# A change to a kernel

A Trainium2 kernel in raw Bass. Each change is traced through the code before it is run; then its result is given, and at the end why.

## The kernel

This version passes the check below. Lines that stand in the diff are not repeated here, as marked.

~~~python
from contextlib import ExitStack
import concourse.bass as bass
from concourse import mybir
F32 = mybir.dt.float32
I32 = mybir.dt.int32
ALU = mybir.AluOpType
ACT = mybir.ActivationFunctionType
P = 128
QUARTERS = 4
ROWS = P // QUARTERS
def tri(j):
    return j * (j + 1) // 2
def dlrm_tower(nc, dense, ids, tables, W_top1, b_top1, W_top2, b_top2, W_top3, W1, b1, W2, b2, out):
    BATCH, ND = dense.shape
    NF = ids.shape[1]
    K = tables[0].shape[1]
    H = W1.shape[0]
    H1, H2 = W_top2.shape
    BLOCKS = BATCH // P
    assert H == P and K == P // QUARTERS and BATCH % P == 0 and H1 % P == 0 and H2 % P == 0
    M1, M2 = H1 // P, H2 // P
    HALF = NF // 2
    assert NF == 2 * HALF and tri(HALF) + 1 <= 96
    NP = tri(HALF)
    ALONE = 96
    ROWS_OF = [ALONE, ALONE + HALF]
    NCH = 2
    NL = NF + 1
    WIDE = NL * QUARTERS
    PER = 4
    GROUPS = ROWS // PER
# ... lines 32 to 58 stand in the diff
        def bank(name):
            return ctx.enter_context(nc.psum_tensor(name, [P, 512], F32))
        def sem(name):
            return ctx.enter_context(nc.semaphore(name))
        idx = sb("idx", [P, BLOCKS, NF], I32)
        idx_now = sb("idx_now", [P, NF], I32)
        emb = sb("emb", [P, NF, K])
        embT = sb("embT", [P, ROWS, NF])
        diag = sb("diag", [P, ROWS, NF + 1, QUARTERS])
        pairs = [sb(f"pairs{c}", [P, ROWS, ROWS_OF[c]]) for c in range(NCH)]
        room_t = sb("room_t", [P, NCH, NL, P])
        T = [room_t[:, c, :, :] for c in range(NCH)]
        w2t = room_t[:, :, :, :].rearrange("p c l h -> p (c l) h")[:, 0:NF, :]
        across = sb("across", [P, N_CROSS, P])
# ... lines 73 to 80 stand in the diff
        w12t = sb("w12t", [P, N_SLOTS, P])
        zero = sb("zero", [P, 1])
        one = sb("one", [P, 1])
        top1 = sb("top1", [P, 2, H1])
        top1d = sb("top1d", [ND + 1, H1])
        top2 = sb("top2", [P, M1, H2])
        top3 = sb("top3", [P, M2])
        b2_sb = sb("b2_sb", [P, 1])
        kb2 = sb("kb2", [P, 1])
        bt2 = sb("bt2", [P, M2])
        dense_nat = sb("dense_nat", [P, BLOCKS, ND + 1])
        denseT = sb("denseT", [ND + 1, BLOCKS, P])
        ident = sb("ident", [P, P])
        z = sb("z", [P, 2, P])
        h1 = sb("h1", [P, M1, P])
        h2 = sb("h2", [P, M2, P])
        y = sb("y", [1, P])
        ring = [bank(f"ring{n}") for n in range(RING)]
# ... lines 99 to 105 stand in the diff
        s_w2 = sem("s_w2")
        s_dense = sem("s_dense")
        s_top = sem("s_top")
        s_ident0 = sem("s_ident0")
        s_ident = sem("s_ident")
        s_idx = sem("s_idx")
        s_emb = [sem(f"s_emb{f}") for f in range(NF)]
        s_room = sem("s_room")
        s_set = sem("s_set")
        s_clear = sem("s_clear")
        s_w1f0 = sem("s_w1f0")
        s_w1f = sem("s_w1f")
        s_turned = sem("s_turned")
        s_pairs = sem("s_pairs")
        s_fold = sem("s_fold")
        s_packed = sem("s_packed")
        s_w12t = sem("s_w12t")
        s_kb2 = sem("s_kb2")
        s_diag = sem("s_diag")
        s_dT_ps = sem("s_dT_ps")
        s_dT = sem("s_dT")
        s_w2t_ps = sem("s_w2t_ps")
        s_w2t = sem("s_w2t")
# ... lines 129 to 139 stand in the diff
        s_h2 = sem("s_h2")
        s_y_ps = sem("s_y_ps")
        s_y = sem("s_y")
        s_out = sem("s_out")
        W12_BATCHES = [range(n, min(n + 4, N_SLOTS)) for n in range(0, N_SLOTS, 4)]
        W2_BATCHES = [range(n, min(n + 4, NF)) for n in range(0, NF, 4)]
        NTOP = 7
        block = ctx.enter_context(nc.Block())
        @block.sync
        def _(sp):
            sp.dma_start(idx[:, :, :], ids.rearrange("(q p) f -> p q f", p=P)).then_inc(s_ids, 16)
            sp.dma_start(room_w[0:P // 2, 0:H * NF], W2.rearrange("h i l -> h (i l)")[0:P // 2, :]).then_inc(s_w2, 16)
            sp.dma_start(w1_nat[:, :, :], W1).then_inc(s_w1, 16)
            sp.dma_start(w1f[:, FW - 1:FW], b1.rearrange("(p o) -> p o", o=1)).then_inc(s_w1, 16)
            sp.dma_start(dense_nat[:, :, 0:ND], dense.rearrange("(q p) d -> p q d", p=P)).then_inc(s_dense, 16)
            sp.dma_start(top1[:, :, :], W_top1[0:2 * P, :].rearrange("(c p) n -> p c n", p=P)).then_inc(s_top, 16)
            sp.dma_start(top1d[0:ND, :], W_top1[2 * P:2 * P + ND, :]).then_inc(s_top, 16)
            sp.dma_start(top1d[ND:ND + 1, :], b_top1.rearrange("(o n) -> o n", o=1)).then_inc(s_top, 16)
            sp.dma_start(top2[:, :, :], W_top2.rearrange("(c p) n -> p c n", p=P)).then_inc(s_top, 16)
            sp.dma_start(b2_sb[:, :], b2.rearrange("(p o) -> p o", o=1)).then_inc(s_top, 16)
            with nc.allow_non_contiguous_dma(reason="a few hundred words"):
                sp.dma_start(bt2[:, :], b_top2.rearrange("(c p) -> p c", p=P)).then_inc(s_top, 16)
                sp.dma_start(top3[:, :], W_top3.rearrange("(c p) o -> p (c o)", p=P)).then_inc(s_top, 16)
            with nc.sync.Fori(0, BLOCKS) as b:
                sp.wait_ge(s_y, b + 1)
                sp.dma_start(out[bass.ds(b * P, P), :].rearrange("p o -> o p"), y[:, :]).then_inc(s_out, 16)
            sp.wait_ge(s_out, 16 * BLOCKS)
        @block.gpsimd
        def _(pool):
            nc.gpsimd.memset(ident[:, :], 0.0).then_inc(s_ident0, 1)
# ... lines 170 to 189 stand in the diff
            gathers(0, False)
            with nc.gpsimd.Fori(1, BLOCKS) as b:
                gathers(b, True)
        @block.scalar
        def _(act):
            act.dma_start(room_w[P // 2:P, 0:H * NF], W2.rearrange("h i l -> h (i l)")[P // 2:P, :]).then_inc(s_w2, 16)
            act.wait_ge(s_set, 1)
            nc.scalar.copy(diag[:, :, :, :].rearrange("p r l q -> p (r l q)"),
                           zero[:, 0:1].to_broadcast([P, ROWS * NL * QUARTERS])).then_inc(s_clear, 1)
            act.wait_ge(s_clear, 1)
            for q in range(QUARTERS):
                last = nc.scalar.copy(diag[q * ROWS:(q + 1) * ROWS, :, NF, q],
                                      one[q * ROWS:(q + 1) * ROWS, 0:1].to_broadcast([ROWS, ROWS]))
            last.then_inc(s_clear, 1)
# ... lines 204 to 226 stand in the diff
                    act.wait_ge(s_T_ps, NG * b + n + 1)
                    rows = ROWS_OF[c]
                    src = ring[n % RING][0:rows, 0:PER * WIDE].rearrange("p (r l q) -> p l r q", r=PER, q=QUARTERS)
                    dst = T[c][0:rows, :, g * PER * QUARTERS:(g + 1) * PER * QUARTERS].rearrange(
# ... lines 231 to 263 stand in the diff
                keep_T(b + 1, GROUPS, GROUPS + GROUPS // 2)
                relu2(b)
                keep_T(b + 1, GROUPS + GROUPS // 2, NG)
                keep_y(b, later)
            tail_of(0, False)
            with nc.scalar.Fori(1, BLOCKS - 1) as b:
                tail_of(b)
            keep_z(BLOCKS - 1)
            relu1(BLOCKS - 1)
            relu2(BLOCKS - 1)
            keep_y(BLOCKS - 1)
        @block.vector
# ... lines 276 to 311 stand in the diff
                dve.wait_ge(s_turned, NF * b + f + 1)
                last = nc.vector.tensor_tensor(pairs[c][:, :, tri(j):tri(j + 1)], embT[:, :, f0:f + 1],
# ... lines 314 to 328 stand in the diff
                        if c == 1:
                            nc.vector.tensor_copy(pairs[1][:, :, ALONE:ALONE + HALF], embT[:, :, 0:HALF])
# ... lines 331 to 399 stand in the diff
            join_own(1, 0).then_inc(s_fold, 1)
            dve.wait_ge(s_fold, 2)
# ... lines 402 to 411 stand in the diff
            pe.wait_ge(s_ident, 1)
            pe.wait_ge(s_dense, 16)
            pe.wait_ge(s_set, 2)
            for b in range(BLOCKS):
# ... lines 416 to 442 stand in the diff
                        r = g * PER + i
                        last = nc.tensor.matmul(ring[n % RING][0:ROWS_OF[c], i * WIDE:(i + 1) * WIDE], pairs[c][:, r, :],
                                                diag[:, r, :, :], start=True, stop=True)
                    last.then_inc(s_T_ps, 1)
            def weigh(b):
                o = z_ps[:, P:2 * P]
# ... lines 449 to 457 stand in the diff
                nc.tensor.matmul(o, w12[0:NP, Z1 + 1, :], T[1][0:NP, NF, :], start=False, stop=False)
# ... lines 459 to 484 stand in the diff
            pe.wait_ge(s_clear, 2)
            sums(0, 0, GROUPS, True)
            sums(0, GROUPS, NG, True)
# ... lines 488 to 499 stand in the diff
                sums(b + 1, 0, GROUPS)
                layer1(b, denseT[:, bass.ds(b, 1), :].rearrange("p o n -> p (o n)"))
                sums(b + 1, GROUPS, GROUPS + GROUPS // 2)
                layer2(b)
                sums(b + 1, GROUPS + GROUPS // 2, NG)
                layer3(b)
            weigh(BLOCKS - 1)
            layer1(BLOCKS - 1, denseT[:, BLOCKS - 1, :])
            layer2(BLOCKS - 1)
            layer3(BLOCKS - 1)
def kernel(**inputs):
    import numpy as np
    import concourse.bacc as bacc
    from concourse.bass_utils import run_bass_kernel_spmd as run
    nc = bacc.Bacc("TRN2", target_bir_lowering=False, num_devices=1)
    arrays, aps = {}, {}
    for name, value in inputs.items():
        a = np.ascontiguousarray(value)
        arrays[f"in_{name}"] = a
        aps[name] = nc.dram_tensor(f"in_{name}", a.shape, mybir.dt.from_np(a.dtype), kind="ExternalInput").ap()
    batch, fields = aps["ids"].shape
    out = nc.dram_tensor("out_y", (batch, 1), F32, kind="ExternalOutput").ap()
    dlrm_tower(nc, aps["dense_ctx"], aps["ids"], [aps[f"tbl_{f}"] for f in range(fields)],
               aps["W_top1"], aps["b_top1"], aps["W_top2"], aps["b_top2"], aps["W_top3"],
               aps["L0_rec_W1"], aps["L0_rec_b1"], aps["L0_rec_W2"], aps["L0_rec_b2"], out)
    return run(nc, [arrays], core_ids=[0]).results[0]["out_y"]
~~~

## The check

Each version is built for the chip and then run in the instruction-level simulator with its race detector on. The run must end, and the outputs must be finite and agree with the reference within bounds. A version can fail by a data race, a semaphore race, a deadlock, NaN or inf, wrong values, a read of memory that it has not written, or a refusal by the build. The simulator fills memory that was never written with NaN and refuses most reads of bytes that still belong to an earlier tile.

## Change 1, to the kernel above

~~~diff
--- before.py
+++ after.py
@@ -32,27 +32,33 @@
     NG = NCH * GROUPS
     RING = 4
     assert PER * WIDE <= 512 and NG % RING == 0
-    SHORT, MOVED, OWN0, HOST = 7, 7, 8, 9
-    assert tri(SHORT) <= 32 and tri(MOVED + 1) <= 64 and tri(HOST + 1) <= 64
-    N_OWN = HALF - OWN0
+    SHORT, SPLIT, MOVED, HOST = 7, 7, 8, 9
+    assert tri(SHORT) <= 32 < tri(SPLIT + 1) <= 64 and tri(MOVED + 1) <= 64 and tri(HOST + 1) <= 64
+    MOVES = 5
+    N_OWN = HALF - HOST
     PER_CHUNK = N_OWN + HALF
     Z1 = NCH * PER_CHUNK
     N_CROSS = (HALF - 1) // QUARTERS
     assert N_CROSS * QUARTERS == HALF - 1
     N_SLOTS = Z1 + 2 + N_CROSS
     def own(c, l):
-        return c * PER_CHUNK + l - OWN0
+        return c * PER_CHUNK + l - HOST
     def cross(c, m):
         return c * PER_CHUNK + N_OWN + m
-    STAY = [(own(c, l), c, HALF * c + l, tri(l + 1)) for c in range(NCH) for l in range(OWN0, HALF) if l != HOST] + \
-           [(cross(c, m), c, HALF * (1 - c) + m, NP + 1) for c in range(NCH) for m in range(SHORT, HALF)]
-    MOVE = [(cross(c, m), c, HALF * (1 - c) + m, ALONE + tri(SHORT)) for c in range(NCH) for m in range(SHORT)] + \
+    STAY = [(own(c, l), c, HALF * c + l, tri(l + 1)) for c in range(NCH) for l in range(HOST + 1, HALF)] + \
+           [(cross(c, m), c, HALF * (1 - c) + m, NP + 1) for c in range(NCH) for m in range(SPLIT + 2, HALF)]
+    MOVE = [(cross(c, m), c, HALF * (1 - c) + m, k) for c in range(NCH)
+            for m, k in [(m, ALONE + tri(SHORT)) for m in range(SHORT)] +
+            [(SPLIT, P), (SPLIT + 1, ALONE + tri(SPLIT + 1) - 32)]] + \
            [(own(c, HOST), c, HALF * c + HOST, 64 + tri(MOVED + 1)) for c in range(NCH)]
-    EARLY = 9
-    PARTS = [0, NF // 3, 2 * NF // 3, NF]
+    EARLY = 6
+    FIRST = 5
+    SPREAD_AT = [12, 13, 14, 15, 22, 23, 24, 25]
+    PARTS = [0, HALF, NF]
     CUTS = [0, HALF, NF - 3, NF]
-    LOW = HALF * HALF
-    FW = LOW + (NF - HALF) * NF + 1
+    NCUT = len(CUTS) - 1
+    SAME = HALF * (HALF + 1)
+    FW = SAME + HALF * HALF + 1
     with ExitStack() as ctx:
         def sb(name, shape, dt=F32):
             return ctx.enter_context(nc.sbuf_tensor(name, shape, dt))
@@ -73,8 +79,8 @@
         w1_nat = sb("w1_nat", [P, NF, NF])
         w1f = sb("w1f", [P, FW])
         F = sb("F", [P, NF, FW])
-        FA = F[:, :, 0:LOW].rearrange("p c (a b) -> p c a b", b=HALF)
-        FB = F[:, :, LOW:FW - 1].rearrange("p c (a b) -> p c a b", b=NF)
+        same = F[:, :, 0:SAME].rearrange("p c (r s) -> p c r s", s=HALF + 1)
+        mixed = F[:, :, SAME:FW - 1].rearrange("p c (b a) -> p c b a", a=HALF)
         room_w = sb("room_w", [P, max(N_SLOTS * P, H * NF)])
         w2_nat = room_w[:, 0:H * NF].rearrange("p (i l) -> p i l", l=NF)
         w12 = room_w[:, 0:N_SLOTS * P].rearrange("p (s h) -> p s h", h=P)
@@ -99,7 +105,7 @@
         z_ps = bank("z_ps")
         h1_ps = bank("h1_ps")
         h2_ps = bank("h2_ps")
-        turn_ps = [h1_ps, bank("turn_ps")]
+        turn_ps = [h1_ps, h2_ps, z_ps, bank("turn_ps")]
         y_ps = h2_ps[0:1, M2 * P:(M2 + 1) * P]
         s_ids = sem("s_ids")
         s_w1 = sem("s_w1")
@@ -129,11 +135,13 @@
         s_F_ps = sem("s_F_ps")
         s_F = sem("s_F")
         s_w12_ps = sem("s_w12_ps")
-        s_w12 = sem("s_w12")
+        s_w12 = [sem("s_w12_act"), sem("s_w12_dve")]
         s_T_ps = sem("s_T_ps")
         s_T = sem("s_T")
-        s_z_ps = sem("s_z_ps")
-        s_z = sem("s_z")
+        s_z2_ps = sem("s_z2_ps")
+        s_z1_ps = sem("s_z1_ps")
+        s_z2 = sem("s_z2")
+        s_z1 = sem("s_z1")
         s_h1_ps = sem("s_h1_ps")
         s_h1 = sem("s_h1")
         s_h2_ps = sem("s_h2_ps")
@@ -170,20 +178,12 @@
             pool.wait_ge(s_ident0, 1)
             nc.gpsimd.affine_select(out=ident[:, :], in_=ident[:, :], compare_op=ALU.not_equal, fill=1.0, base=0,
                                     pattern=[[-1, P]], channel_multiplier=1).then_inc(s_ident, 1)
-            pool.wait_ge(s_ids, 16)
             def gathers(b, later):
                 for part in range(len(PARTS) - 1):
-                    f0, f1 = PARTS[part], PARTS[part + 1]
-                    if later:
-                        pool.wait_ge(s_turned, b * NF - NF + f1)
-                        pool.sem_inc(s_room, 1)
-                    ids_now = (idx[:, bass.ds(b, 1), f0:f1].rearrange("p o f -> p (o f)") if later
-                               else idx[:, b, f0:f1])
-                    nc.gpsimd.tensor_copy(idx_now[:, f0:f1], ids_now).then_inc(s_idx, 1)
                     pool.wait_ge(s_idx, b * (len(PARTS) - 1) + part + 1)
                     if later:
                         pool.sem_inc(s_room, 1)
-                    for f in range(f0, f1):
+                    for f in range(PARTS[part], PARTS[part + 1]):
                         nc.gpsimd.indirect_dma_start(emb[:, f, :], None, tables[f],
                                                      bass.IndirectOffsetOnAxis(ap=idx_now[:, f:f + 1], axis=0)
                                                      ).then_inc(s_emb[f], 16)
@@ -204,23 +204,34 @@
             act.wait_ge(s_dT_ps, 1)
             nc.scalar.copy(denseT[:, :, :].rearrange("p b (r q) -> p b q r", q=QUARTERS),
                            h1_ps[0:ND + 1, :].rearrange("p (b q r) -> p b q r", b=BLOCKS, q=QUARTERS)).then_inc(s_dT, 1)
-            for n, batch in enumerate(W2_BATCHES):
+            def keep_w2t(n):
+                batch = W2_BATCHES[n]
                 act.wait_ge(s_w2t_ps, n + 1)
-                nc.scalar.copy(w2t[:, batch[0]:batch[-1] + 1, :],
-                               ring[n % 2][:, 0:len(batch) * P].rearrange("p (l h) -> p l h", h=P)).then_inc(s_w2t, 1)
+                nc.scalar.copy(w2t[:, batch[0]:batch[-1] + 1, :], turn_ps[n % 2 + 1][:, 0:len(batch) * P].rearrange(
+                    "p (l h) -> p l h", h=P)).then_inc(s_w2t, 1)
+            def spread(b, part, q):
+                f0, f1 = CUTS[part], CUTS[part + 1]
+                quarter = slice(q * ROWS, (q + 1) * ROWS)
+                if q == 0:
+                    act.wait_ge(s_turned, NF * b + f1)
+                last = nc.scalar.copy(diag[quarter, :, f0:f1, q], embT[quarter, :, f0:f1])
+                if q == QUARTERS - 1:
+                    last.then_inc(s_diag, 1)
+            keep_w2t(0)
+            keep_w2t(1)
             for c in range(NF):
                 act.wait_ge(s_F_ps, c + 1)
-                nc.scalar.copy(F[:, c, :], ring[2 + c % 2][:, 0:FW]).then_inc(s_F, 1)
+                nc.scalar.copy(F[:, c, :], ring[c % RING][:, 0:FW]).then_inc(s_F, 1)
+                if c % 4 == 3 and c // 4 + 2 < len(W2_BATCHES):
+                    keep_w2t(c // 4 + 2)
+                if c in SPREAD_AT:
+                    part, q = divmod(SPREAD_AT.index(c), QUARTERS)
+                    spread(0, part, q)
+            for part in range(len(SPREAD_AT) // QUARTERS, NCUT):
+                for q in range(QUARTERS):
+                    spread(0, part, q)
             act.wait_ge(s_top, 16 * NTOP)
             nc.scalar.mul(kb2[:, :], b2_sb[:, :], float(K)).then_inc(s_kb2, 1)
-            def spread(b):
-                for part in range(len(CUTS) - 1):
-                    f0, f1 = CUTS[part], CUTS[part + 1]
-                    act.wait_ge(s_turned, NF * b + f1)
-                    for q in range(QUARTERS):
-                        quarter = slice(q * ROWS, (q + 1) * ROWS)
-                        last = nc.scalar.copy(diag[quarter, :, f0:f1, q], embT[quarter, :, f0:f1])
-                    last.then_inc(s_diag, 1)
             def keep_T(b, first, end):
                 for n in range(first, end):
                     c, g = divmod(n, GROUPS)
@@ -231,33 +242,36 @@
                         "p l (r q) -> p l r q", q=QUARTERS)
                     nc.scalar.copy(dst, src).then_inc(s_T, 1)
             def keep_z(b):
-                act.wait_ge(s_z_ps, b + 1)
-                nc.scalar.copy(z[:, 0, :], z_ps[:, 0:P])
-                nc.scalar.activation(z[:, 1, :], z_ps[:, P:2 * P], ACT.Identity, bias=kb2[:, 0:1]).then_inc(s_z, 1)
+                act.wait_ge(s_z2_ps, b + 1)
+                nc.scalar.activation(z[:, 1, :], z_ps[:, P:2 * P], ACT.Identity, bias=kb2[:, 0:1]).then_inc(s_z2, 1)
+                act.wait_ge(s_z1_ps, b + 1)
+                nc.scalar.copy(z[:, 0, :], z_ps[:, 0:P]).then_inc(s_z1, 1)
             def relu1(b):
-                act.wait_ge(s_h1_ps, b + 1)
-                nc.scalar.activation(h1[:, :, :], h1_ps[:, 0:M1 * P].rearrange("p (m n) -> p m n", n=P),
-                                     ACT.Relu).then_inc(s_h1, 1)
+                for m in range(M1):
+                    act.wait_ge(s_h1_ps, M1 * b + m + 1)
+                    nc.scalar.activation(h1[:, m, :], h1_ps[:, m * P:(m + 1) * P], ACT.Relu).then_inc(s_h1, 1)
             def relu2(b):
-                act.wait_ge(s_h2_ps, b + 1)
                 for m in range(M2):
-                    last = nc.scalar.activation(h2[:, m, :], h2_ps[:, m * P:(m + 1) * P], ACT.Relu, bias=bt2[:, m:m + 1])
-                last.then_inc(s_h2, 1)
+                    act.wait_ge(s_h2_ps, M2 * b + m + 1)
+                    nc.scalar.activation(h2[:, m, :], h2_ps[:, m * P:(m + 1) * P], ACT.Relu,
+                                         bias=bt2[:, m:m + 1]).then_inc(s_h2, 1)
             def keep_y(b, later=True):
                 act.wait_ge(s_y_ps, b + 1)
                 if later:
                     act.wait_ge(s_out, 16 * b)
                 nc.scalar.copy(y[:, :].rearrange("p (q r) -> p r q", q=QUARTERS),
                                y_ps.rearrange("p (r q) -> p r q", q=QUARTERS)).then_inc(s_y, 1)
-            spread(0)
             keep_T(0, 0, NG)
-            for n, slots in enumerate(W12_BATCHES):
+            for n in range(0, len(W12_BATCHES), 2):
+                slots = W12_BATCHES[n]
                 act.wait_ge(s_w12_ps, n + 1)
-                nc.scalar.copy(w12[:, slots[0]:slots[-1] + 1, :], turn_ps[n % 2][:, 0:len(slots) * P].rearrange(
-                    "p (s h) -> p s h", h=P)).then_inc(s_w12, 1)
+                nc.scalar.copy(w12[:, slots[0]:slots[-1] + 1, :], turn_ps[n % 4][:, 0:len(slots) * P].rearrange(
+                    "p (s h) -> p s h", h=P)).then_inc(s_w12[0], 1)
             act.wait_ge(s_kb2, 1)
             def tail_of(b, later=True):
-                spread(b + 1)
+                for part in range(NCUT):
+                    for q in range(QUARTERS):
+                        spread(b + 1, part, q)
                 keep_z(b)
                 keep_T(b + 1, 0, GROUPS)
                 relu1(b)
@@ -276,36 +290,23 @@
         def _(dve):
             nc.vector.memset(zero[:, :], 0.0)
             nc.vector.memset(one[:, :], 1.0).then_inc(s_set, 1)
+            dve.wait_ge(s_ids, 16)
+            for part in range(len(PARTS) - 1):
+                fields = slice(PARTS[part], PARTS[part + 1])
+                nc.vector.tensor_copy(idx_now[:, fields], idx[:, 0, fields]).then_inc(s_idx, 1)
             nc.vector.memset(dense_nat[:, :, ND:ND + 1], 1.0)
             nc.vector.memset(across[:, :, :], 0.0)
             for c in range(NCH):
                 nc.vector.memset(pairs[c][:, :, NP:NP + 1], 1.0)
                 nc.vector.memset(pairs[c][:, :, NP + 1:ALONE], 0.0)
             nc.vector.memset(w12t[:, :, :], 0.0).then_inc(s_set, 1)
-            dve.wait_ge(s_w1, 32)
-            low = w1f[:, 0:LOW].rearrange("p (a b) -> p a b", b=HALF)
-            high = w1f[:, LOW:FW - 1].rearrange("p (a b) -> p a b", b=NF)
-            turned = w1_nat[:, :, :].rearrange("p a b -> p b a")
-            nc.vector.tensor_tensor(low, w1_nat[:, 0:HALF, 0:HALF], turned[:, 0:HALF, 0:HALF], ALU.add)
-            nc.vector.tensor_tensor(high, w1_nat[:, HALF:NF, :], turned[:, HALF:NF, :], ALU.add).then_inc(s_w1f0, 1)
-            flat = w1_nat[:, :, :].rearrange("p a b -> p (a b)")
-            dve.wait_ge(s_w1f0, 1)
-            nc.vector.tensor_copy(w1f[:, 0:LOW:HALF + 1], flat[:, 0:HALF * (NF + 1) - NF:NF + 1])
-            nc.vector.tensor_copy(w1f[:, LOW + HALF:FW - 1:NF + 1],
-                                  flat[:, HALF * (NF + 1):NF * NF:NF + 1]).then_inc(s_w1f, 1)
-            dve.wait_ge(s_w1f, 1)
-            dve.wait_ge(s_set, 2)
-            for c, rows in enumerate((low, high)):
-                for j in range(HALF):
-                    nc.vector.tensor_copy(w12t[:, Z1 + c, tri(j):tri(j + 1)], rows[:, j, HALF * c:HALF * c + j + 1])
-            nc.vector.tensor_copy(w12t[:, Z1, NP:NP + 1], w1f[:, FW - 1:FW])
-            nc.vector.tensor_copy(w12t[:, Z1, ALONE:ALONE + HALF], high[:, HALF - 1, 0:HALF])
-            for q in range(QUARTERS):
-                nc.vector.tensor_copy(w12t[:, Z1 + 2:N_SLOTS, q * ROWS:q * ROWS + HALF],
-                                      high[:, q * N_CROSS:(q + 1) * N_CROSS, 0:HALF])
-            def turn(b, f):
+            def turn(b, f, last_block):
                 dve.wait_ge(s_emb[f], 16 * (b + 1))
                 nc.vector.transpose(embT[:, :, f], emb[:, f, :]).then_inc(s_turned, 1)
+                if f + 1 in PARTS and not last_block:
+                    fields = slice(PARTS[PARTS.index(f + 1) - 1], f + 1)
+                    ids_next = idx[:, bass.ds(b + 1, 1), fields].rearrange("p o f -> p (o f)") if not isinstance(b, int) else idx[:, b + 1, fields]
+                    nc.vector.tensor_copy(idx_now[:, fields], ids_next).then_inc(s_idx, 1)
             def multiply(b, f):
                 c, j = divmod(f, HALF)
                 f0 = HALF * c
@@ -314,15 +315,15 @@
                                                embT[:, :, f:f + 1].to_broadcast([P, ROWS, j + 1]), ALU.mult)
                 if j == HALF - 1:
                     last.then_inc(s_pairs, 1)
-            def products(b, c, later, first=0, end=HALF):
+            def products(b, c, later, first=0, end=HALF, last_block=False):
                 if later and c == 0:
                     dve.wait_ge(s_pairs, NCH * b)
                 for j in range(first, end + (end == HALF)):
                     f = HALF * c + j
                     if j < HALF:
                         if later and f in CUTS:
-                            dve.wait_ge(s_diag, 3 * b - 2 + CUTS.index(f))
-                        turn(b, f)
+                            dve.wait_ge(s_diag, NCUT * (b - 1) + 1 + CUTS.index(f))
+                        turn(b, f, last_block)
                     if j == 0:
                         if later:
                             dve.wait_ge(s_T_ps, NG * b - NG + GROUPS * (c + 1))
@@ -331,69 +332,117 @@
                     else:
                         multiply(b, f - 1)
             def pack(b):
+                def move(c):
+                    own_l, cross_l = HALF * c, HALF * (1 - c)
+                    nc.vector.tensor_copy(T[c][ALONE:ALONE + tri(SHORT), cross_l:cross_l + SHORT, :],
+                                          T[c][0:tri(SHORT), own_l:own_l + SHORT, :])
+                    nc.vector.tensor_copy(T[c][ALONE:P, cross_l + SPLIT, :], T[c][0:32, own_l + SPLIT, :])
+                    left = tri(SPLIT + 1) - 32
+                    return nc.vector.tensor_copy(T[c][ALONE:ALONE + left, cross_l + SPLIT + 1, :],
+                                                 T[c][32:32 + left, own_l + SPLIT, :])
+                def move_to_host(c):
+                    return nc.vector.tensor_copy(T[c][64:64 + tri(MOVED + 1), HALF * c + HOST, :],
+                                                 T[c][0:tri(MOVED + 1), HALF * c + MOVED, :])
                 dve.wait_ge(s_T, NG * b + GROUPS)
-                nc.vector.tensor_copy(T[0][ALONE:ALONE + tri(SHORT), HALF:HALF + SHORT, :], T[0][0:tri(SHORT), 0:SHORT, :])
-                nc.vector.tensor_copy(T[0][64:64 + tri(MOVED + 1), HOST, :],
-                                      T[0][0:tri(MOVED + 1), MOVED, :]).then_inc(s_packed, 1)
+                move(0).then_inc(s_packed, 1)
+                move_to_host(0).then_inc(s_packed, 1)
                 dve.wait_ge(s_T, NG * b + NG)
                 alone = T[1][ALONE:ALONE + HALF, HALF:NF, :]
                 for q in range(QUARTERS):
                     nc.vector.tensor_copy(across[q * ROWS:q * ROWS + HALF, :, :], alone[:, q * N_CROSS:(q + 1) * N_CROSS, :])
                 nc.vector.tensor_copy(T[0][ALONE:ALONE + HALF, NF, :], alone[:, HALF - 1, :]).then_inc(s_packed, 1)
-                nc.vector.tensor_copy(T[1][ALONE:ALONE + tri(SHORT), 0:SHORT, :],
-                                      T[1][0:tri(SHORT), HALF:HALF + SHORT, :]).then_inc(s_packed, 1)
-                dve.wait_ge(s_packed, 4 * b + 2)
-                nc.vector.tensor_copy(T[1][64:64 + tri(MOVED + 1), HALF + HOST, :],
-                                      T[1][0:tri(MOVED + 1), HALF + MOVED, :]).then_inc(s_packed, 1)
+                move(1).then_inc(s_packed, 1)
+                dve.wait_ge(s_packed, MOVES * b + 3)
+                move_to_host(1).then_inc(s_packed, 1)
             def own_rows(c, l0, l1, j, n):
                 at = tri(j)
                 if l1 <= SHORT:
-                    return w12t[:, cross(c, l0):cross(c, l1), ALONE + at:ALONE + at + n]
+                    return [(w12t[:, cross(c, l0):cross(c, l1), ALONE + at:ALONE + at + n], 0, n)]
+                if l0 == SPLIT:
+                    low = max(0, min(n, 32 - at))
+                    return [(w12t[:, cross(c, l0 + k):cross(c, l0 + k) + 1, ALONE + at + i0 - 32 * k:ALONE + at + i1 - 32 * k],
+                             i0, i1) for k, i0, i1 in ((0, 0, low), (1, low, n)) if i0 < i1]
                 if l0 == MOVED:
-                    return w12t[:, own(c, HOST):own(c, HOST) + 1, 64 + at:64 + at + n]
-                return w12t[:, own(c, l0):own(c, l1), at:at + n]
+                    return [(w12t[:, own(c, HOST):own(c, HOST) + 1, 64 + at:64 + at + n], 0, n)]
+                return [(w12t[:, own(c, l0):own(c, l1), at:at + n], 0, n)]
             def ranges(l0):
-                return [(max(a, l0), b) for a, b in ((0, SHORT), (MOVED, OWN0), (OWN0, HALF)) if max(a, l0) < b]
+                ends = ((0, SHORT), (SPLIT, MOVED), (MOVED, HOST), (HOST, HALF))
+                return [(max(a, l0), b) for a, b in ends if max(a, l0) < b]
+            def F_own(c, w, a, b):
+                w = slice(HALF * c + w.start, HALF * c + w.stop) if isinstance(w, slice) else HALF * c + w
+                if c == 0:
+                    return same[:, w, a, b]
+                return same[:, w, b, slice(a.start + 1, a.stop + 1) if isinstance(a, slice) else a + 1]
             def join_own(c, step):
-                R, f0 = (FA, FB)[c], HALF * c
+                swap = "p i l -> p l i"
                 for j in range(HALF):
                     if step == 0:
-                        last = nc.vector.tensor_copy(own_rows(c, j, j + 1, j, j + 1), R[:, f0 + j, j:j + 1, f0:f0 + j + 1])
+                        for l0, l1 in [r for r in ranges(j) if r[0] == j]:
+                            for rows, i0, i1 in own_rows(c, j, j + 1, j, j + 1):
+                                last = nc.vector.tensor_copy(rows[:, 0, :], F_own(c, j, j, slice(i0, i1)))
                         for l0, l1 in ranges(j + 1):
-                            last = nc.vector.tensor_tensor(
-                                own_rows(c, l0, l1, j, j + 1), R[:, f0 + l0:f0 + l1, j, f0:f0 + j + 1],
-                                R[:, f0 + j, l0:l1, f0:f0 + j + 1], ALU.add)
+                            for rows, i0, i1 in own_rows(c, l0, l1, j, j + 1):
+                                second = F_own(c, j, slice(l0, l1), slice(i0, i1))
+                                last = nc.vector.tensor_tensor(rows, F_own(c, slice(l0, l1), j, slice(i0, i1)),
+                                                               second if c == 0 else second.rearrange(swap), ALU.add)
                     elif j > 0:
                         for l0, l1 in ranges(j):
-                            rows = own_rows(c, l0, l1, j, j)
-                            last = nc.vector.tensor_tensor(
-                                rows, rows, R[:, f0:f0 + j, l0:l1, f0 + j].rearrange("p i l -> p l i"), ALU.add)
+                            for rows, i0, i1 in own_rows(c, l0, l1, j, j):
+                                third = F_own(c, slice(i0, i1), slice(l0, l1), j)
+                                last = nc.vector.tensor_tensor(rows, rows, third.rearrange(swap), ALU.add)
                 return last
             def join_cross(c, step):
+                swap = "p i l -> p l i"
                 for j in range(HALF):
-                    at = tri(j)
-                    rows = w12t[:, cross(c, 0):cross(c, HALF), at:at + j + 1]
+                    rows = w12t[:, cross(c, 0):cross(c, HALF), tri(j):tri(j) + j + 1]
                     if step == 0 and c == 0:
-                        last = nc.vector.tensor_tensor(rows, FA[:, HALF:NF, j, 0:j + 1], FB[:, j, :, 0:j + 1], ALU.add)
+                        last = nc.vector.tensor_tensor(rows, same[:, HALF:NF, j, 0:j + 1], mixed[:, j, :, 0:j + 1], ALU.add)
                     elif step == 0:
-                        last = nc.vector.tensor_tensor(
-                            rows, FB[:, 0:HALF, j, HALF:HALF + j + 1],
-                            FB[:, HALF + j, 0:j + 1, 0:HALF].rearrange("p i l -> p l i"), ALU.add)
+                        last = nc.vector.tensor_tensor(rows, same[:, 0:HALF, 0:j + 1, j + 1],
+                                                       mixed[:, HALF + j, 0:j + 1, :].rearrange(swap), ALU.add)
                     elif j > 0:
-                        third = (FB[:, 0:j, :, j] if c == 0 else FB[:, HALF:HALF + j, j, 0:HALF])
+                        third = mixed[:, 0:j, :, j] if c == 0 else mixed[:, HALF:HALF + j, j, :]
                         rows = rows[:, :, 0:j]
-                        last = nc.vector.tensor_tensor(rows, rows, third.rearrange("p i l -> p l i"), ALU.add)
+                        last = nc.vector.tensor_tensor(rows, rows, third.rearrange(swap), ALU.add)
                 if step == 0:
                     other = slice(HALF * (1 - c), HALF * (2 - c))
                     last = nc.vector.tensor_copy(w12t[:, cross(c, 0):cross(c, HALF), NP:NP + 1], F[:, other, FW - 1:FW])
                 return last
-            products(0, 0, False)
+            products(0, 0, False, 0, FIRST)
+            dve.wait_ge(s_w1, 32)
+            w1_same = w1f[:, 0:SAME].rearrange("p (r s) -> p r s", s=HALF + 1)
+            w1_mixed = w1f[:, SAME:FW - 1].rearrange("p (b a) -> p b a", a=HALF)
+            turned = w1_nat[:, :, :].rearrange("p a b -> p b a")
+            flat = w1_nat[:, :, :].rearrange("p a b -> p (a b)")
+            nc.vector.tensor_tensor(w1_mixed, w1_nat[:, HALF:NF, 0:HALF], turned[:, HALF:NF, 0:HALF], ALU.add)
+            nc.vector.tensor_tensor(w1_same[:, :, 0:HALF], w1_nat[:, 0:HALF, 0:HALF], turned[:, 0:HALF, 0:HALF],
+                                    ALU.add).then_inc(s_w1f0, 1)
+            dve.wait_ge(s_w1f0, 1)
+            for r in range(HALF):
+                b_r = HALF + r
+                last = nc.vector.tensor_tensor(w1_same[:, r, r + 1:HALF + 1], w1_nat[:, b_r, b_r:NF],
+                                               turned[:, b_r, b_r:NF], ALU.add)
+            last.then_inc(s_w1f0, 1)
+            dve.wait_ge(s_w1f0, 2)
+            nc.vector.tensor_copy(w1f[:, 0:SAME:HALF + 2], flat[:, 0:HALF * (NF + 1) - NF:NF + 1])
+            nc.vector.tensor_copy(w1f[:, 1:SAME:HALF + 2], flat[:, HALF * (NF + 1):NF * NF:NF + 1]).then_inc(s_w1f, 1)
+            products(0, 0, False, FIRST)
             products(0, 1, False, 0, EARLY)
+            dve.wait_ge(s_set, 2)
             dve.wait_ge(s_F, HALF)
             join_own(0, 0).then_inc(s_fold, 1)
             dve.wait_ge(s_fold, 1)
             join_own(0, 1)
             products(0, 1, False, EARLY)
+            dve.wait_ge(s_w1f, 1)
+            for j in range(HALF):
+                nc.vector.tensor_copy(w12t[:, Z1, tri(j):tri(j + 1)], w1_same[:, j, 0:j + 1])
+                nc.vector.tensor_copy(w12t[:, Z1 + 1, tri(j):tri(j + 1)], w1_same[:, 0:j + 1, j + 1])
+            nc.vector.tensor_copy(w12t[:, Z1, NP:NP + 1], w1f[:, FW - 1:FW])
+            nc.vector.tensor_copy(w12t[:, Z1, ALONE:ALONE + HALF], w1_mixed[:, HALF - 1, :])
+            for q in range(QUARTERS):
+                nc.vector.tensor_copy(w12t[:, Z1 + 2:N_SLOTS, q * ROWS:q * ROWS + HALF],
+                                      w1_mixed[:, q * N_CROSS:(q + 1) * N_CROSS, :])
             dve.wait_ge(s_F, NF)
             join_cross(0, 0)
             join_cross(1, 0)
@@ -402,10 +451,18 @@
             join_cross(0, 1)
             join_cross(1, 1)
             join_own(1, 1).then_inc(s_w12t, 1)
-            with nc.vector.Fori(1, BLOCKS) as b:
+            for n in range(1, len(W12_BATCHES), 2):
+                slots = W12_BATCHES[n]
+                dve.wait_ge(s_w12_ps, n + 1)
+                nc.vector.tensor_copy(w12[:, slots[0]:slots[-1] + 1, :], turn_ps[n % 4][:, 0:len(slots) * P].rearrange(
+                    "p (s h) -> p s h", h=P)).then_inc(s_w12[1], 1)
+            with nc.vector.Fori(1, BLOCKS - 1) as b:
                 products(b, 0, True)
                 pack(b - 1)
                 products(b, 1, True)
+            products(BLOCKS - 1, 0, True, last_block=True)
+            pack(BLOCKS - 2)
+            products(BLOCKS - 1, 1, True, last_block=True)
             pack(BLOCKS - 1)
         @block.tensor
         def _(pe):
@@ -416,27 +473,32 @@
                 last = nc.tensor.transpose(h1_ps[0:ND + 1, b * P:(b + 1) * P], dense_nat[:, b, :], ident[:, :])
             last.then_inc(s_dT_ps, 1)
             pe.wait_ge(s_w2, 32)
-            for n, batch in enumerate(W2_BATCHES):
+            def turn_w2(n):
+                batch = W2_BATCHES[n]
                 if n >= 2:
                     pe.wait_ge(s_w2t, n - 1)
                 for l in batch:
-                    last = nc.tensor.transpose(ring[n % 2][:, (l - batch[0]) * P:(l - batch[0] + 1) * P],
+                    last = nc.tensor.transpose(turn_ps[n % 2 + 1][:, (l - batch[0]) * P:(l - batch[0] + 1) * P],
                                                w2_nat[:, :, l], ident[:, :])
                 last.then_inc(s_w2t_ps, 1)
+            turn_w2(0)
+            turn_w2(1)
             pe.wait_ge(s_w1f, 1)
             for c in range(NF):
                 pe.wait_ge(s_w2t, c // 4 + 1)
-                if c >= 2:
-                    pe.wait_ge(s_F, c - 1)
-                nc.tensor.matmul(ring[2 + c % 2][:, 0:FW], w2t[:, c, :], w1f[:, :],
+                if c >= RING:
+                    pe.wait_ge(s_F, c - RING + 1)
+                nc.tensor.matmul(ring[c % RING][:, 0:FW], w2t[:, c, :], w1f[:, :],
                                  start=True, stop=True).then_inc(s_F_ps, 1)
+                if c % 4 == 1 and c // 4 + 2 < len(W2_BATCHES):
+                    turn_w2(c // 4 + 2)
             def sums(b, first, end, fresh=False):
                 for n in range(first, end):
                     c, g = divmod(n, GROUPS)
                     if n == first:
                         pe.wait_ge(s_pairs, NCH * b + c + 1)
                     if n == 0:
-                        pe.wait_ge(s_diag, (len(CUTS) - 1) * (b + 1))
+                        pe.wait_ge(s_diag, NCUT * (b + 1))
                     if not fresh or n >= RING:
                         pe.wait_ge(s_T, NG * b + n - RING + 1)
                     for i in range(PER):
@@ -449,9 +511,10 @@
                 pe.wait_ge(s_T, NG * b + NG)
                 for i, (slot, c, l, k) in enumerate(STAY):
                     nc.tensor.matmul(o, w12[0:k, slot, :], T[c][0:k, l, :], start=(i == 0), stop=False)
-                pe.wait_ge(s_packed, 4 * b + 4)
+                pe.wait_ge(s_packed, MOVES * (b + 1))
                 for i, (slot, c, l, k) in enumerate(MOVE):
-                    nc.tensor.matmul(o, w12[0:k, slot, :], T[c][0:k, l, :], start=False, stop=(i == len(MOVE) - 1))
+                    last = nc.tensor.matmul(o, w12[0:k, slot, :], T[c][0:k, l, :], start=False, stop=(i == len(MOVE) - 1))
+                last.then_inc(s_z2_ps, 1)
                 o = z_ps[:, 0:P]
                 k = ALONE + HALF
                 nc.tensor.matmul(o, w12[0:k, Z1, :], T[0][0:k, NF, :], start=True, stop=False)
@@ -459,26 +522,29 @@
                 for i in range(N_CROSS):
                     last = nc.tensor.matmul(o, w12[0:k, Z1 + 2 + i, :], across[0:k, i, :], start=False,
                                             stop=(i == N_CROSS - 1))
-                last.then_inc(s_z_ps, 1)
+                last.then_inc(s_z1_ps, 1)
             def layer1(b, dense_block):
-                pe.wait_ge(s_z, b + 1)
                 for m in range(M1):
                     o = h1_ps[:, m * P:(m + 1) * P]
                     cols = slice(m * P, (m + 1) * P)
                     nc.tensor.matmul(o, top1d[:, cols], dense_block, start=True, stop=False)
-                    nc.tensor.matmul(o, top1[:, 0, cols], z[:, 0, :], start=False, stop=False)
-                    last = nc.tensor.matmul(o, top1[:, 1, cols], z[:, 1, :], start=False, stop=True)
-                last.then_inc(s_h1_ps, 1)
+                    if m == 0:
+                        pe.wait_ge(s_z2, b + 1)
+                    nc.tensor.matmul(o, top1[:, 1, cols], z[:, 1, :], start=False, stop=False)
+                    if m == 0:
+                        pe.wait_ge(s_z1, b + 1)
+                    nc.tensor.matmul(o, top1[:, 0, cols], z[:, 0, :], start=False, stop=True).then_inc(s_h1_ps, 1)
             def layer2(b):
-                pe.wait_ge(s_h1, b + 1)
                 for m in range(M2):
                     for c in range(M1):
+                        if m == 0:
+                            pe.wait_ge(s_h1, M1 * b + c + 1)
                         last = nc.tensor.matmul(h2_ps[:, m * P:(m + 1) * P], top2[:, c, m * P:(m + 1) * P], h1[:, c, :],
                                                 start=(c == 0), stop=(c == M1 - 1))
-                last.then_inc(s_h2_ps, 1)
+                    last.then_inc(s_h2_ps, 1)
             def layer3(b):
-                pe.wait_ge(s_h2, b + 1)
                 for m in range(M2):
+                    pe.wait_ge(s_h2, M2 * b + m + 1)
                     last = nc.tensor.matmul(y_ps, top3[:, m:m + 1], h2[:, m, :], start=(m == 0), stop=(m == M2 - 1))
                 last.then_inc(s_y_ps, 1)
             pe.wait_ge(s_F, NF)
@@ -488,12 +554,13 @@
             pe.wait_ge(s_w12t, 1)
             pe.wait_ge(s_dT, 1)
             for n, slots in enumerate(W12_BATCHES):
-                if n >= 2:
-                    pe.wait_ge(s_w12, n - 1)
+                if n >= 4:
+                    pe.wait_ge(s_w12[n % 2], n // 2 - 1)
                 for i, slot in enumerate(slots):
-                    last = nc.tensor.transpose(turn_ps[n % 2][:, i * P:(i + 1) * P], w12t[:, slot, :], ident[:, :])
+                    last = nc.tensor.transpose(turn_ps[n % 4][:, i * P:(i + 1) * P], w12t[:, slot, :], ident[:, :])
                 last.then_inc(s_w12_ps, 1)
-            pe.wait_ge(s_w12, len(W12_BATCHES))
+            for side in range(2):
+                pe.wait_ge(s_w12[side], (len(W12_BATCHES) + 1 - side) // 2)
             pe.wait_ge(s_top, 16 * NTOP)
             with nc.tensor.Fori(0, BLOCKS - 1) as b:
                 weigh(b)
~~~

### Trace

1. The diff, in order.
 - Constants: SHORT, SPLIT, MOVED, HOST, the slot maps STAY and MOVE, the cuts, FW and the layout of `F` (`same`, `mixed`).
 - `turn_ps` becomes four banks: h1_ps, h2_ps, z_ps and its own.
 - `s_w12` splits into an ACT and a DVE semaphore; `s_z` splits into `s_z2` and `s_z1`.
 - gpsimd: the index copies leave the queue.
 - ACT: W2 turns, F copies and spreads are interleaved; keep_z, relu1 and relu2 signal per piece.
 - DVE: index copies, w1f folding, `pack`, `join_own`, `join_cross`, and half of the w12 copies.
 - PE: turn_w2, F over four ring banks, `weigh` with two signals, and layers 1 to 3 with per-piece waits.

2. Sizes. `N_CROSS * QUARTERS == HALF - 1` together with `CUTS`, EARLY and SPREAD_AT fits HALF = 13, NF = 26. Then NP = 91, ALONE = 96, NG = 16, and BLOCKS is 4 if the 512 columns of h1_ps hold all blocks. Asserts: tri(7) = 28 <= 32 < tri(8) = 36 <= 64, tri(9) = 45, tri(10) = 55, all true. N_OWN = 4, PER_CHUNK = 17, Z1 = 34, N_SLOTS = 39, SAME = 182, FW = 352. Buffers shrink, so space is no question.

3. Does any operand read unwritten T rows? T[0] gets rows 0..95 from keep_T. The MOVE entries read k = 124 (rows 96..123 moved), 128 (rows 96..127), 100 (rows 96..99) and 109 (rows 64..108). Each is covered by `move` or `move_to_host`. Start partitions are 0, 32, 64 and 96. `own_rows` for SPLIT at j = 7 has at = 28 and low = 4: columns 124..127 of cross 7, then 96..99 of cross 8, which matches `move`. Coverage is complete.

4. w1f. Rows of 14: s <= r holds the first half, s > r the second. `w1f[:, 0:SAME:HALF + 2]` steps 15 and gives 13 elements (0..180); `1:SAME:15` gives 1..181, also 13. The flat slices 0..324 and 351..675 step 27 give 13 each. The overlapping writes are separated by waits on s_w1f0 at 1 and 2. In `F_own`, c = 1 reads `same[:, w, b, a+1]` with b <= a in all uses, and the swaps give p l i. `join_cross` for c = 1 uses `same[:, m, i, j+1]`, `mixed[:, 13+j, i, m]` and `mixed[:, 13+i, j, m]`. Values are right.

5. Gathers. Is emb or idx_now overwritten too early? `turn` waits s_emb of every field in order, then the copy at f = 12 or 25 increments s_idx, behind the transposes on VectorE's strict FIFO. Block b, part p waits 2b + p + 1; the start gives 2, each non-final block gives 2 more. Only DVE increments it. The removed wait on s_ids now stands before the DVE copies. No fault here.

6. Banks during setup. PE puts W2 batches in turn_ps[1] and [2]; turn_w2(2) at c = 1 waits s_w2t >= 1. At c = 8 PE waits s_w2t >= 3, supplied by keep_w2t(2) after F copy 3. At c = 24 it waits 7, supplied after F copy 19. F at c = 4 waits s_F >= 1, and at c = 25 waits 22. Spread part 0 at c = 12 needs 13 turned fields, which DVE does before waiting s_F >= 13; part 1 at c = 22 needs 23, done before DVE waits s_F = 26. No cycle.

7. w12 has 10 batches. PE n = 4 waits s_w12[0] >= 1, n = 5 waits s_w12[1] >= 1, n = 9 waits >= 3. Final waits are 5 and 5. ACT and DVE read different banks here. The MOVES count is 5 increments in `pack`, and `MOVES * b + 3` follows the reads of `alone`. These counts agree.

8. `weigh` and keep_z. The z2 chain writes `z_ps[:, P:2 * P]` and ends `last.then_inc(s_z2_ps, 1)`. PE then goes on at once with `o = z_ps[:, 0:P]`: matmuls for Z1, Z1+1 and three across slots, ending in s_z1_ps. ACT waits only `act.wait_ge(s_z2_ps, b + 1)` and reads `z_ps[:, P:2 * P]`. Could anything hold the five matmuls until that read ends? Between the two chains PE has no wait at all, and s_z2 is waited only in layer1. z_ps is one [P, 512] fp32 tensor, one 2 KiB bank, all quadrants. The columns are disjoint, but the Trainium skill (PSUM page) says collision goes by bank and quadrant, disjoint columns included, and is neither arbitrated nor stalled. Before the change ACT waited s_z_ps, which followed both chains.

9. Does it occur for certain? For block 3, ACT reaches keep_z(3) from keep_y(2) with no spread between, while PE runs weigh(3) with more than twenty matmuls first. ACT is waiting when s_z2_ps arrives, and five 128-column fp32 matmuls follow. Nothing orders the pair on any schedule.

10. The same shape recurs. layer1 increments s_h1_ps after m = 0 and at once writes `h1_ps[:, P:2P]`, while relu1 reads `h1_ps[:, 0:P]`. The exact H1 is not printed, but the top-layer chunks share the bank whenever M1 > 1. layer2 and relu2 do the same in h2_ps if M2 > 1. layer3 then writes y_ps, also inside h2_ps, after s_h2 = M2*b + 1 while relu2 may read the next chunk.

11. Could wrong numbers come from start flags? The z2 chain has finished when the z1 chain clears the bank's bits, and only bits are cleared. Accumulation is sound.

12. Weighing: setup, index mapping, counts and waits all hold. The fault met first should be the unordered ScalarE read against TensorE writes in z_ps (or in h1_ps shortly after), a PSUM bank conflict. The remaining doubt is whether the detector judges by bank rather than by bytes; judged by bytes, the version would pass.

Verdict before the run: it fails with a data race (chance of passing: 27 in 100).

### Result

The version failed with a data race.

~~~text
PsumBankConflict: PSUM bank conflict (core 0): Activation READ(z_ps) and the earlier PE WRITE(z_ps) both use PSUM bank 4, partitions 0-31, and nothing orders them: the earlier instruction is PE instruction #198 and engine Activation is only synchronized with PE instructions through #193.
Prior Instruction I-1697 :  PE Matmult out=[dt.float32@z_ps_set:[[512, 128], [1, 128]]] in=[dt.float32@across_set+256:[[384, 109], [1, 128]], dt.float32@room_w_set+4864:[[4992, 109], [1, 128]]] start_tensor_calc=False stop_tensor_calc=True tile_size=(128, 128) tile_position=(0, 0)  update:S[s_z1_ps]++1
Current Instruction I-416 : ACT Activation wait:S[s_z2_ps]>=1 out=[dt.float32@z_set+128:[[256, 128], [1, 128]]] in=[dt.float32@z_ps_set+128:[[512, 128], [1, 128]], dt.float32@kb2_set:[[1, 128], [1, 1]], 1, 0] func=ActivationFunctionType.Identity  update:S[s_z2]++1
~~~

## Trying a fix

Step 8 found it: PE #198, the last `across` matmul raising `s_z1_ps`, writes bank 4, while Activation, released by `s_z2_ps` at #193, reads it, five matmuls short. The spare `turn_ps[3]` keeps the early read; step 10's h1_ps and h2_ps slips get whole-bank waits.

~~~diff
--- before.py
+++ after.py
@@ -246,12 +246,12 @@
                 nc.scalar.activation(z[:, 1, :], z_ps[:, P:2 * P], ACT.Identity, bias=kb2[:, 0:1]).then_inc(s_z2, 1)
                 act.wait_ge(s_z1_ps, b + 1)
-                nc.scalar.copy(z[:, 0, :], z_ps[:, 0:P]).then_inc(s_z1, 1)
+                nc.scalar.copy(z[:, 0, :], turn_ps[3][:, 0:P]).then_inc(s_z1, 1)
             def relu1(b):
                 for m in range(M1):
-                    act.wait_ge(s_h1_ps, M1 * b + m + 1)
+                    act.wait_ge(s_h1_ps, M1 * (b + 1))
                     nc.scalar.activation(h1[:, m, :], h1_ps[:, m * P:(m + 1) * P], ACT.Relu).then_inc(s_h1, 1)
             def relu2(b):
                 for m in range(M2):
-                    act.wait_ge(s_h2_ps, M2 * b + m + 1)
+                    act.wait_ge(s_h2_ps, M2 * (b + 1))
                     nc.scalar.activation(h2[:, m, :], h2_ps[:, m * P:(m + 1) * P], ACT.Relu,
                                          bias=bt2[:, m:m + 1]).then_inc(s_h2, 1)
@@ -516,5 +516,5 @@
                     last = nc.tensor.matmul(o, w12[0:k, slot, :], T[c][0:k, l, :], start=False, stop=(i == len(MOVE) - 1))
                 last.then_inc(s_z2_ps, 1)
-                o = z_ps[:, 0:P]
+                o = turn_ps[3][:, 0:P]
                 k = ALONE + HALF
                 nc.tensor.matmul(o, w12[0:k, Z1, :], T[0][0:k, NF, :], start=True, stop=False)
@@ -545,5 +545,5 @@
             def layer3(b):
                 for m in range(M2):
-                    pe.wait_ge(s_h2, M2 * b + m + 1)
+                    pe.wait_ge(s_h2, M2 * (b + 1))
                     last = nc.tensor.matmul(y_ps, top3[:, m:m + 1], h2[:, m, :], start=(m == 0), stop=(m == M2 - 1))
                 last.then_inc(s_y_ps, 1)
~~~

The z chains no longer share a bank. PE waits for both `s_w12` totals before reusing `turn_ps[3]`, and layer1 waits for `s_z1` before the next block writes it. Each relu waits for its whole layer, and layer3 waits for every relu2 read before writing y_ps. The totals equal the increments already issued, so no deadlock should follow, and no bank is added. A second fault hidden in the large rewrite remains the main risk. Chance of passing: 86 in 100.

The patched version passed the check.

The run passed, so the reported pair is gone and the whole-bank waits bring no deadlock; the version was not run on a chip. The patch cures the fault: the z overlap stays, now across two banks. Where M1 or M2 is above 1, it gives up the overlap of relu1 with layer1, relu2 with layer2 and layer3 with relu2, although layer2 can still start on the first h1 chunk. The h1_ps and h2_ps waits were not tested alone.

## Why change 1 failed

The deciding rule, in the message and on the Trainium skill's PSUM page, is that two engines must be ordered per bank and 32-partition quadrant, not per address. Before the change, ACT waited for `s_z_ps`, incremented after both chains. On a chip (not run) the page says such overlap is not arbitrated: it raises `PSUM_COLLISION` and colliding reads mostly return wrong data, so harm is real if the accesses overlap in time.

The trace in hindsight. The forecast before the first run was right, and step 8 decided it: one bank, no PE wait between the chains, and disjoint columns that do not help. Step 2 inferred HALF = 13 from the printed asserts and constants, since the value of NF is not printed; the message's `[384, 109]` and `[4992, 109]` agree with N_CROSS = 3, k = 96 + 13 and 39 slots. Step 9 argued from block 3, while the message meets the pair at block 0. The result settles step 12's doubt: the detector judges by bank. The conflicts that step 10 names in h1_ps and h2_ps were never reported: the first run stopped at z_ps, and the patched version already orders those accesses. They exist only where M1 or M2 is above 1, and neither value is printed, so the runs do not show whether those waits were needed.

To carry over. When one completion signal over several accumulation chains is split into one per chain, check whether the chains share a PSUM bank and a 32-partition quadrant of it: unless something else orders them, the early reader on another engine can then meet the next chain's writes, and disjoint columns do not separate them.
